# A change to a kernel

A Trainium2 kernel in Tile for eight cores. Each change is traced through the code before it is run; then its result is given, and at the end why.

## The inputs

From the reference program:

~~~python
kernel_name = 'mk_adj_resnorm_d1_adj_512_9267eb'
def setup_float32(seed: int = 0):
    np.random.seed(seed)
    _w = jnp.asarray
    def _rec_inputs():
        import jax
        import jax.numpy as jnp
        _gk = jax.random.key(0)
        x = -0.0002928 + 1 * jax.random.normal(jax.random.fold_in(_gk, 1), (16, 1024, 512), jnp.float32)
        _w = (1.0 + jnp.arange(1024, dtype=jnp.float32)) ** -0.5
        _w = _w / _w.mean()
        _pij = jnp.clip(0.00390625 * _w[:, None] * _w[None, :], 0.0, 1.0)
        _a = jax.random.uniform(jax.random.fold_in(_gk, 2), (1024, 1024)) < _pij
        _af = _a.astype(jnp.float32)
        adj = _af
        return x, adj
    x, adj = _rec_inputs()
    def _L0_gnn_setup():
        import jax, jax.numpy as jnp
        import numpy as np
        B, N, D, H = (4, 2048, 512, 8)
        HD = D // H
        key = jax.random.key(0)
        ks = jax.random.split(key, 10)
        x = jax.random.normal(ks[0], (B, N, D), dtype=jnp.float32)
        adj = (jax.random.uniform(ks[1], (N, N)) < 0.1).astype(jnp.float32)
        s = 1.0 / np.sqrt(D)
        Wq = jax.random.normal(ks[2], (D, D), dtype=jnp.float32) * s
        Wk = jax.random.normal(ks[3], (D, D), dtype=jnp.float32) * s
        Wv = jax.random.normal(ks[4], (D, D), dtype=jnp.float32) * s
        Wo = jax.random.normal(ks[5], (D, D), dtype=jnp.float32) * s
        bq = jnp.zeros((D,), jnp.float32)
        bk = jnp.zeros((D,), jnp.float32)
        bv = jnp.zeros((D,), jnp.float32)
        bo = jnp.zeros((D,), jnp.float32)
        return {'x': x, 'adj': adj, 'Wq': Wq, 'bq': bq, 'Wk': Wk, 'bk': bk, 'Wv': Wv, 'bv': bv, 'Wo': Wo, 'bo': bo}
    _L0_gnn_all = _L0_gnn_setup()
    _L0_gnn_in = {k: v for k, v in _L0_gnn_all.items() if k in ('Wq', 'bq', 'Wk', 'bk', 'Wv', 'bv', 'Wo', 'bo', )}
    del _L0_gnn_all
    return {
        "x": x,
        "adj": adj,
        "L0_gnn_Wq": _L0_gnn_in["Wq"],
        "L0_gnn_bq": _L0_gnn_in["bq"],
        "L0_gnn_Wk": _L0_gnn_in["Wk"],
        "L0_gnn_bk": _L0_gnn_in["bk"],
        "L0_gnn_Wv": _L0_gnn_in["Wv"],
        "L0_gnn_bv": _L0_gnn_in["bv"],
        "L0_gnn_Wo": _L0_gnn_in["Wo"],
        "L0_gnn_bo": _L0_gnn_in["bo"],
    }
def setup_inputs():
    return {k: jnp.asarray(v).astype(jnp.bfloat16) for k, v in setup_float32(0).items()}
~~~

## The kernel

This version passes the check below.

~~~python
import concourse.bass as bass
import concourse.tile as tile
from concourse import mybir
from concourse.kernels.custom_comms.operand import get_peer_info
from concourse.libnrt import PhysicalAddress, logical_to_physical_core_id
from contextlib import ExitStack
import random
BF = mybir.dt.bfloat16
F32 = mybir.dt.float32
ALU = mybir.AluOpType
AF = mybir.ActivationFunctionType
ET = mybir.EngineType
N, D, H, HD = 1024, 512, 8, 64
NB = 2
KT = N // 128
BIG = 3.0e38
TINY = 1.0e-30
EPS = 1e-5
RZ_MIN, RZ_MAX = 1.0e-30, 1.0e20
CHUNKS = ((512, 256, 256), (256, 256, 256, 128, 128))
PT_BUFS = 10
SEED, SPREAD = 697, 0.05
EVAC_ACT = (('K', 0),)
SB0 = 12
ON_ACT = ((1, 6), (1, 7))
BUFS = {"m": 2, "s": 3, "pt": PT_BUFS}
LEAD0, LEAD1, V0, VLEAD, VSTEP, BKEY, OKEY, OSTEP = 1.2, 4, 0.8, 3, 0.5, 2, 2.5, 1.5
GROUPS = [(0, 1), (2, 3), (4, 5), (6, 7)] + [(i,) for i in range(8, 16)]
def input_shard_spec():
    return {"x": (("core_a", "core_b", "hbm"), None, None)}
AT_X = {(0, 0): 3.6, (0, 1): 7.9, (1, 0): 21.0, (1, 1): 23.0}
AT_W = {"K0": 4.1, "Q0": 5.7, "K": 14.4, "Q": 15.6, "V": 9.6, "O": 26.0}
AT_M = (13.2, 19.5)
SMIN, SHUN, HOR = 3, 3, 0
YKEY = 1
def stages(chunks):
    return [(b, p, sum(qs[:i]), qn) for b, qs in enumerate(chunks) for i, qn in enumerate(qs) for p in range(H // 2)]
def plan_tasks():
    tasks = {}
    def add(name, eng, dur, deps, key, alloc=None, free=None, at=0.0, lag=0.0):
        tasks[name] = dict(eng=eng, dur=dur, deps=list(deps), key=key, alloc=alloc, free=free, at=at, lag=lag)
    STAGES = stages(CHUNKS)
    first = {}
    for s, (b, p, q0, qn) in enumerate(STAGES):
        for k in (("K", b, p), ("Q", b, p, q0 // 512), ("V", b)):
            first.setdefault(k, s)
    for (k, b, *a), s in first.items():
        early = s - (LEAD1 if b else LEAD0)
        if k in "KQ":
            for h in range(2) if k == "K" else a[1:]:
                nm = (k, b, a[0], h)
                at = max(AT_X[(b, h)], AT_W[k if a[0] else k + "0"])
                add(nm, "PE", 1.05, [], early + (.1 * h if k == "K" else .05), alloc="m", at=at)
                add((k + "e", *nm[1:]), *(("ACT", .48) if (k, b) in EVAC_ACT else ("DVE", .66)), [nm], s, free="m", at=6.3)
        else:
            for kt in range(KT):
                add(("V", b, kt), "PE", 1.05, [], V0 + .1 * kt if s == 0 else s - VLEAD + VSTEP * kt, alloc="m",
                    at=max(AT_X[(b, kt // 4)], AT_W["V"]))
                add(("Ve", b, kt), "ACT", .478, [("V", b, kt)], s, free="m")
    for h in range(2):
        add(("MP", h), "DVE", 1.135, [], 0, at=AT_M[h])
    add(("B",), "PE", 1.32, [], BKEY, alloc="m", at=AT_W["O"])
    add(("Be",), "DVE", .6, [("B",)], 0, free="m")
    for i in range(4):
        add(("P", i), "POOL", 4.0, [("Be",)], i, at=AT_W["O"] + 7)
    need = {}
    for s, (b, p, q0, qn) in enumerate(STAGES):
        nu, nk = qn // 64, 512 // qn
        for u in range(nu):
            halves = {kt // 4 for kt in range(u * nk, u * nk + nk)}
            add(("S", s, u), "PE", .263, [("Ke", b, p, h) for h in halves] + [("Qe", b, p, q0 // 512)], s, alloc="s")
            add(("X", s, u), "ACT", .904, [("S", s, u)], s + .5, alloc="pt" if u % 2 == 0 else None, free="s")
            if qn < 512:
                add(("M", s, u), "DVE", .6, [("X", s, u), ("MP", q0 // 512)], s + .5)
            elif u % 2:
                add(("M", s, u // 2), "DVE", 1.135, [("X", s, u - 1), ("X", s, u), ("MP", q0 // 512)], s + .5)
        parts = max(1, qn // 256)
        per = qn // 128 // parts
        for part in range(parts):
            add(("AV", s, part), "PE", .54 * per, [("M", s, i) for i in range(nu // 2 if qn == 512 else nu)] + [("Ve", b, kt) for kt in range(KT)],
                s + 1, alloc="m", free="pt" if part == parts - 1 else None)
            add(("R", s, part), "DVE", .09, [("AV", s, part)], s)
            add(("N", s, part), "DVE", .065 + .135 * per, [("R", s, part)], s, free=("m", ("AV", s, part)))
            for j in range(per):
                need.setdefault((b, q0 // 128 + part * per + j), []).append((s, q0 // 128, ("N", s, part)))
    for (b, qt), d in need.items():
        s, qt0, _ = max(d)
        key = s + OKEY + OSTEP * (qt - qt0)
        add(("T", b, qt), "PE", .27, [n for _, _, n in d], key, alloc="m")
        add(("Te", b, qt), "ACT", .48, [("T", b, qt)], 0, free="m")
        final = (b, qt) == (NB - 1, KT - 1)
        add(("O", b, qt), "PE", 1.32 if final else 1.05, [("Te", b, qt), ("P", 2 * b + qt // 4)], key + .01, alloc="m")
        if not final:
            add(("Y", b, qt), "DVE", .6, [("O", b, qt)], s + YKEY, free="m")
        add(("BS", b, qt), "DVE", .6, [("O" if final else "Y", b, qt)], s + YKEY)
        add(("L", b, qt), "DVE", .08, [("BS", b, qt)], s + YKEY)
        done = ("L", b, qt)
        if (b, qt) in ON_ACT:
            done = ("Z", b, qt)
            add(done, *(("ACT", .71) if qt < KT - 1 else ("DVE", .5)), [("L", b, qt)], 0, lag=.9)
        if (b, qt) == (NB - 1, KT - 1):
            for i in range(2):
                add(("F", i), "DVE", 1.2 - .7 * i, [n for n in tasks if n[0] == "N"] + [("F", 0)][:i], 60)
        add(("G", b, qt), "DMA", 4.3 if 8 * b + qt < SB0 else 2.95, [done], 8 * b + qt, lag=3.5 if done[0] == "Z" else 6.5)
    rnd = random.Random(SEED)
    for name, t in tasks.items():
        if name[0] in ("K", "Q", "V", "AV", "T", "O"):
            t["key"] += rnd.uniform(-SPREAD, SPREAD)
    return tasks
def plan_order(tasks, bufs, lat=.13, switch=.11, log=None):
    users, waits, ready = {}, {}, {}
    pend = {"PE": set(), "ACT": set(), "DVE": set(), "POOL": set(), "DMA": set()}
    for n, t in tasks.items():
        waits[n] = len(t["deps"])
        ready[n] = t["at"]
        for d in t["deps"]:
            users.setdefault(d, []).append(n)
        if not t["deps"]:
            pend[t["eng"]].add(n)
    units = [n[1:] for n in tasks if n[0] == "S"]
    s_next = x_next = 0
    clock = {e: 0.0 for e in pend}
    count = {k: 0 for k in bufs}
    freed = {k: {} for k in bufs}
    slot = {}
    rows = False
    order = []
    def free_at(tag, ahead=0):
        i = count[tag] + ahead - bufs[tag]
        return 0.0 if i < 0 else freed[tag].get(i)
    while len(order) < len(tasks):
        best = None
        for e in pend:
            cands = []
            for n in pend[e]:
                if n[0] == "S" and n[1:] != units[s_next] or n[0] == "X" and n[1:] != units[x_next]:
                    continue
                st = max(clock[e], ready[n])
                if tasks[n]["alloc"]:
                    at = free_at(tasks[n]["alloc"])
                    if at is None:
                        continue
                    st = max(st, at)
                cands.append((st, n))
            if cands:
                st = min(c[0] for c in cands)
                if best is None or st < best[0]:
                    best = (st, e, sorted((tasks[n]["key"], n) for t, n in cands if t <= st + 1e-9))
        st, e, now = best
        name = now[0][1]
        if e == "PE":
            sc = [n for _, n in now if n[0] == "S"]
            rest = [n for _, n in now if n[0] != "S"]
            if rest:
                name = rest[0]
            if sc:
                nfree = 0
                while nfree < bufs["s"]:
                    at = free_at("s", nfree)
                    if at is None or at > st:
                        break
                    nfree += 1
                if rows or nfree >= SMIN or not rest or nfree and nfree >= SHUN and clock["ACT"] <= st + HOR:
                    name = sc[0]
        t = tasks[name]
        end = st + t["dur"]
        if e == "PE" and (name[0] == "S") != rows:
            rows = not rows
            end += switch
        clock[e] = end
        order.append(name)
        if log is not None:
            log.append((st, end, e, name))
        pend[e].discard(name)
        s_next = min(s_next + (name[0] == "S"), len(units) - 1)
        x_next = min(x_next + (name[0] == "X"), len(units) - 1)
        if t["alloc"]:
            slot[(t["alloc"], name)] = count[t["alloc"]]
            count[t["alloc"]] += 1
        if t["free"] == "pt":
            for (tag, user), i in slot.items():
                if tag == "pt" and user[1] == name[1]:
                    freed["pt"][i] = end + lat
        elif t["free"]:
            tag, user = t["free"] if isinstance(t["free"], tuple) else (t["free"], t["deps"][0])
            freed[tag][slot[(tag, user)]] = end + lat
        for d in users.get(name, []):
            waits[d] -= 1
            ready[d] = max(ready[d], end + tasks[d]["lag"] + lat)
            if waits[d] == 0:
                pend[tasks[d]["eng"]].add(d)
    return order
def kernel(tc: tile.TileContext, ins: dict, outs: list) -> None:
    nc = tc.nc
    out = outs[0]
    x = ins["x"]
    stage_dram = nc.dram_tensor("stage_dram", [SB0, 8, 128, D], BF, kind="Internal")
    redo_dram = nc.dram_tensor("redo_dram", [8, 128, 16, D], BF, kind="Internal")
    groups = [list(range(8))]
    pid = nc.sync.partition_id()
    STAGES = stages(CHUNKS)
    order = plan_order(plan_tasks(), BUFS)
    with ExitStack() as es:
        P = lambda **k: es.enter_context(tc.tile_pool(**k))
        const = P(name="const", bufs=1)
        work = P(name="work", bufs=3)
        main = es.enter_context(ExitStack())
        pp = main.enter_context(tc.tile_pool(name="pp", bufs=PT_BUFS))
        sps = main.enter_context(tc.tile_pool(name="sps", bufs=3, space=bass.MemoryType.PSUM))
        mps = main.enter_context(tc.tile_pool(name="mps", bufs=2, space=bass.MemoryType.PSUM))
        W = {n: const.tile([128, 4, D], BF, name=n) for n in ("Wv", "Wo")}
        W0 = {n: const.tile([128, 4, 128], BF, name=n + "0") for n in ("Wk", "Wq")}
        W1 = {n: const.tile([128, 4, D - 128], BF, name=n + "1") for n in ("Wk", "Wq")}
        xT = [const.tile([128, 4, N], BF, name=f"xT{b}") for b in range(NB)]
        xb = [const.tile([128, KT, D], BF, name=f"xb{b}") for b in range(NB)]
        mask = const.tile([128, KT, N], BF, name="mask")
        bqk = [const.tile([128, 4], BF, name=f"bqk{i}") for i in range(3)]
        bo_r = const.tile([1, D], BF, name="bo_r")
        ident = const.tile([128, 128], BF, name="ident")
        ones_r = const.tile([1, 128], BF, name="ones_r")
        warm = const.tile([128, 512], BF, name="warm")
        def wload(eng, t, n, c0=0, c1=D):
            eng.dma_start(out=t[:], in_=ins["L0_gnn_" + n][:, c0:c1].rearrange("(c p) n -> p c n", p=128))
        def tload(dst, src, hh):
            nc.sync.dma_start_transpose(out=dst[:, :, hh * 512:(hh + 1) * 512], in_=src[hh * 512:(hh + 1) * 512, :])
        def bload(eng, i, n):
            with nc.allow_non_contiguous_dma(reason="bias columns"):
                eng.dma_start(out=bqk[i][:], in_=ins["L0_gnn_" + n][:].rearrange("(c p) -> p c", p=128))
        nc.gpsimd.memset(warm[:], 0.0)
        for i in range(2):
            nc.sync.dma_start_transpose(out=xT[0][:, :, i * 256:(i + 1) * 256], in_=x[0, i * 256:(i + 1) * 256, :])
        wload(nc.scalar, W0["Wk"], "Wk", 0, 128)
        wload(nc.scalar, W0["Wq"], "Wq", 0, 128)
        bload(nc.scalar, 0, "bq")
        bload(nc.scalar, 1, "bk")
        tload(xT[0], x[0, :, :], 1)
        wload(nc.sync, W["Wv"], "Wv")
        tload(mask, ins["adj"], 0)
        wload(nc.sync, W1["Wk"], "Wk", 128, D)
        wload(nc.sync, W1["Wq"], "Wq", 128, D)
        tload(mask, ins["adj"], 1)
        tload(xT[1], x[1, :, :], 0)
        tload(xT[1], x[1, :, :], 1)
        wload(nc.sync, W["Wo"], "Wo")
        bload(nc.sync, 2, "bv")
        nc.sync.dma_start(out=bo_r[:], in_=ins["L0_gnn_bo"][:].unsqueeze(0))
        for b in range(NB):
            for hh in range(2):
                nc.sync.dma_start(out=xb[b][:, hh * 4:hh * 4 + 4, :],
                                  in_=x[b, hh * 512:hh * 512 + 512, :].rearrange("(t p) d -> p t d", p=128))
        lim = const.tile([128, KT], F32, name="lim")
        deg = const.tile([128, KT, 8], BF, name="deg")
        ones_c = const.tile([128, 1], BF, name="ones_c")
        nc.gpsimd.memset(ones_c[:], 1.0)
        bqk_f = const.tile([128, 2, 4], F32, name="bqk_f")
        nc.gpsimd.memset(ones_r[:], 1.0)
        mhalf = const.tile([128, 1], F32, name="mhalf")
        nc.gpsimd.memset(mhalf[:], -0.5)
        nc.gpsimd.memset(ident[:], 0.0)
        nc.gpsimd.affine_select(out=ident[:], in_=ident[:], pattern=[[-1, 128]], compare_op=ALU.not_equal,
                                fill=1.0, base=0, channel_multiplier=1)
        V = [const.tile([128, KT, H, 65], BF, name=f"V{b}") for b in range(NB)]
        for b in range(NB):
            nc.gpsimd.memset(V[b][:, :, :, 64:65], 1.0)
        rz_all = const.tile([128, NB * KT, H], F32, name="rz_all")
        qT, kT, attn = {}, {}, {}
        arrive = const.tile([128, 16 - SB0, 8, D], BF, name="arrive")
        cB = const.tile([128, D], BF, name="cB")
        safe = const.tile([128, 2], F32, name="safe")
        safe8 = const.tile([128, 8, 2], F32, name="safe8")
        held = {}
        def bank(name):
            held[name] = t = mps.tile([128, 512], F32, name="m", tag="m")
            return t
        def do_MP(hh):
            nc.vector.tensor_scalar(mask[:, :, hh * 512:(hh + 1) * 512], mask[:, :, hh * 512:(hh + 1) * 512],
                                    BIG, TINY, op0=ALU.mult, op1=ALU.max)
        def proj(w, name, b, p, h):
            store, tag = (kT, "kT") if w == "Wk" else (qT, "qT")
            if (b, p) not in store:
                store[(b, p)] = work.tile([128, N], BF, name=tag, tag=tag, bufs=5)
            ps = bank(name)
            n = 256 if (b, p, h) == (0, 0, 0) else 512
            for t in range(0, 512, n):
                for c in range(4):
                    nc.tensor.matmul(ps[:, t:t + n], lhsT=(W0[w][:, c, :] if p == 0 else W1[w][:, c, (p - 1) * 128:p * 128]),
                                     rhs=xT[b][:, c, h * 512 + t:h * 512 + t + n], start=c == 0, stop=c == 3)
        def do_K(b, p, h):
            proj("Wk", ("K", b, p, h), b, p, h)
        def do_Q(b, p, h):
            proj("Wq", ("Q", b, p, h), b, p, h)
        def evac(t, i, name, k, b, p, h):
            ps, to = held.pop(name), t[:, h * 512:(h + 1) * 512]
            if (k, b) in EVAC_ACT:
                nc.scalar.activation(to, ps[:], AF.Identity, bias=bqk_f[:, i, p:p + 1])
            else:
                nc.vector.tensor_scalar(to, ps[:], bqk_f[:, i, p:p + 1], None, op0=ALU.add)
        def do_Ke(b, p, h):
            evac(kT[(b, p)], 1, ("K", b, p, h), "K", b, p, h)
        def do_Qe(b, p, h):
            evac(qT[(b, p)], 0, ("Q", b, p, h), "Q", b, p, h)
        def do_V(b, kt):
            ps = bank(("V", b, kt))
            for c in range(4):
                nc.tensor.matmul(ps[:], lhsT=xT[b][:, c, kt * 128:(kt + 1) * 128], rhs=W["Wv"][:, c, :],
                                 start=c == 0, stop=c == 3)
        def do_Ve(b, kt):
            nc.scalar.activation(V[b][:, kt, :, 0:64], held.pop(("V", b, kt))[:].rearrange("p (h d) -> p h d", h=H), AF.Copy)
        def do_B():
            ps = bank(("B",))
            for c in range(4):
                nc.tensor.matmul(ps[:], lhsT=bqk[2][:, c:c + 1].to_broadcast([128, 128]), rhs=W["Wo"][:, c, :],
                                 start=c == 0, stop=False)
            nc.tensor.matmul(ps[:], lhsT=ones_r[:], rhs=bo_r[:], start=False, stop=True)
        def do_Be():
            nc.vector.tensor_copy(cB[:], held.pop(("B",))[:])
        def do_P(i):
            xs = xb[i // 2][:, i % 2 * 4:i % 2 * 4 + 4, :]
            nc.gpsimd.tensor_tensor(xs, xs, cB[:].unsqueeze(1).to_broadcast([128, 4, D]), op=ALU.add)
        def count_load(t):
            held[("adj", t)] = arow = work.tile([128, N], BF, name="arow", tag="arow", bufs=2)
            nc.sync.dma_start(out=arow[:], in_=ins["adj"][t * 128:(t + 1) * 128, :])
        def count(t):
            arow = held.pop(("adj", t))
            w = N // 2
            while w >= 8:
                nc.gpsimd.tensor_tensor(arow[:, 0:w] if w > 8 else deg[:, t, :], arow[:, 0:w], arow[:, w:2 * w], op=ALU.add)
                w //= 2
        ptiles = {}
        def do_S(s, u):
            b, p, q0, qn = STAGES[s]
            held[("S", s, u)] = ps = sps.tile([128, 2, 512], F32, name="s", tag="s")
            nk = 512 // qn
            for i in range(nk):
                kt = u * nk + i
                for h in range(2):
                    nc.tensor.matmul(ps[:, h, i * qn:(i + 1) * qn],
                                     lhsT=kT[(b, p)][h * 64:(h + 1) * 64, kt * 128:(kt + 1) * 128],
                                     rhs=qT[(b, p)][h * 64:(h + 1) * 64, q0:q0 + qn], start=True, stop=True)
        def do_X(s, u):
            if u % 2 == 0:
                ptiles[(s, u // 2)] = pp.tile([128, 2, 2, 512], BF, name="pt", tag="pt")
            nc.scalar.activation(ptiles[(s, u // 2)][:, u % 2, :, :], held.pop(("S", s, u))[:], AF.Exp, scale=0.125)
        def do_M(s, up):
            b, p, q0, qn = STAGES[s]
            if qn == 512:
                pt = ptiles[(s, up)]
                m = mask[:, 2 * up:2 * up + 2, q0:q0 + 512].unsqueeze(2).to_broadcast([128, 2, 2, 512])
                nc.vector.tensor_tensor(pt[:], pt[:], m, op=ALU.min)
            else:
                nk, u = 512 // qn, up
                m = mask[:, u * nk:u * nk + nk, q0:q0 + qn].unsqueeze(1).to_broadcast([128, 2, nk, qn])
                v = ptiles[(s, u // 2)][:, u % 2, :, :].rearrange("p h (k q) -> p h k q", k=nk)
                nc.vector.tensor_tensor(v, v, m, op=ALU.min)
        def do_AV(s, part):
            b, p, q0, qn = STAGES[s]
            held[("AV", s, part)] = ps = mps.tile([128, 2, 2, 65], F32, name="m", tag="m")
            nk = 512 // qn
            for j in range(min(2, qn // 128)):
                q = (part * 2 + j) * 128
                for h in range(2):
                    for kt in range(KT):
                        u, i = kt // nk, kt % nk
                        nc.tensor.matmul(ps[:, j, h, :], lhsT=ptiles[(s, u // 2)][:, u % 2, h, i * qn + q:i * qn + q + 128],
                                         rhs=V[b][:, kt, 2 * p + h, :], start=kt == 0, stop=kt == KT - 1)
        def rz_of(s, part):
            b, p, q0, qn = STAGES[s]
            t = b * KT + q0 // 128 + part * 2
            return rz_all[:, t:t + min(2, qn // 128), 2 * p:2 * p + 2]
        def do_R(s, part):
            nj = min(2, STAGES[s][3] // 128)
            nc.vector.reciprocal(rz_of(s, part), held[("AV", s, part)][:, 0:nj, :, 64])
        def do_N(s, part):
            b, p, q0, qn = STAGES[s]
            ps = held.pop(("AV", s, part))
            qt = q0 // 128 + part * 2
            if (b, qt // 2) not in attn:
                attn[(b, qt // 2)] = work.tile([128, 2, D], BF, name="attn", tag="attn", bufs=6)
            nj = min(2, qn // 128)
            at = attn[(b, qt // 2)][:, qt % 2:qt % 2 + nj, p * 128:(p + 1) * 128]
            nc.vector.tensor_tensor(at.rearrange("p j (h d) -> p j h d", h=2), ps[:, 0:nj, :, 0:64],
                                    rz_of(s, part).unsqueeze(3).to_broadcast([128, nj, 2, 64]), op=ALU.mult)
        def do_T(b, qt):
            held[("T", b, qt)] = tp = mps.tile([128, 4, 128], BF, name="m", tag="m")
            for p in range(4):
                nc.tensor.transpose(tp[:, p, :], attn[(b, qt // 2)][:, qt % 2, p * 128:(p + 1) * 128], ident[:])
        def do_Te(b, qt):
            held[("aT", b, qt)] = aT = work.tile([128, 4, 128], BF, name="aT", tag="aT", bufs=3)
            nc.scalar.activation(aT[:], held.pop(("T", b, qt))[:], AF.Copy)
        def do_O(b, qt):
            aT = held.pop(("aT", b, qt))
            ps = bank(("O", b, qt))
            final = (b, qt) == (NB - 1, KT - 1)
            if final:
                nc.tensor.matmul(ps[:], lhsT=ident[:], rhs=xb[b][:, qt, :], start=True, stop=False)
                held[("Y", b, qt)] = held.pop(("O", b, qt))
            for p in range(4):
                nc.tensor.matmul(ps[:], lhsT=aT[:, p, :], rhs=W["Wo"][:, p, :], start=p == 0 and not final, stop=p == 3)
        def do_Y(b, qt):
            held[("Y", b, qt)] = y = work.tile([128, D], F32, name="y", tag="y", bufs=3)
            nc.vector.tensor_tensor(y[:], held.pop(("O", b, qt))[:], xb[b][:, qt, :], op=ALU.add)
        with tc.collective(replica_groups=groups, shared_outs=[stage_dram[:, :, :, :], arrive[:], safe8[:], redo_dram[:, :, :, :]],
                           sems=len(GROUPS) + 2) as cc:
            def do_BS(b, qt):
                held[("BS", b, qt)] = st = work.tile([128, 6], F32, name="st", tag="st")
                nc.vector.bn_stats(st[:], held[("Y", b, qt)][:])
            def do_L(b, qt):
                y, st = held.pop(("Y", b, qt)), held.pop(("BS", b, qt))
                mv = work.tile([128, 2], F32, name="mv", tag="mv")
                nc.vector.bn_aggr(mv[:], st[:])
                rs = work.tile([128, 3], F32, name="rs", tag="rs")
                nc.gpsimd.tensor_scalar_add(rs[:, 1:2], mv[:, 1:2], EPS)
                nc.gpsimd.tensor_tensor(rs[:, 0:1], rs[:, 1:2], mhalf[:], op=ALU.pow)
                o = work.tile([128, D], BF, name="o", tag="o", bufs=4)
                if (b, qt) in ON_ACT:
                    if qt < KT - 1:
                        nc.gpsimd.tensor_scalar(rs[:, 2:3], mv[:, 0:1], rs[:, 0:1], -1.0, op0=ALU.mult, op1=ALU.mult)
                    held[("L", b, qt)] = (y, mv, rs, o)
                    if (b, qt) == (NB - 1, KT - 1):
                        held["last"] = True
                        share_flags()
                else:
                    nc.gpsimd.tensor_scalar(o[:], y[:], mv[:, 0:1], rs[:, 0:1], op0=ALU.subtract, op1=ALU.mult)
                    send(b * 8 + qt, o)
            def do_Z(b, qt):
                y, mv, rs, o = held.pop(("L", b, qt))
                if qt < KT - 1:
                    nc.scalar.activation(o[:], y[:], AF.Identity, scale=rs[:, 0:1], bias=rs[:, 2:3])
                else:
                    nc.vector.tensor_scalar(o[:], y[:], mv[:, 0:1], rs[:, 0:1], op0=ALU.subtract, op1=ALU.mult)
                send(b * 8 + qt, o)
            def do_F(i):
                if i == 0:
                    nc.vector.tensor_reduce(lim[:], deg[:], axis=mybir.AxisListType.X, op=ALU.max)
                    nc.vector.tensor_scalar(lim[:], lim[:], 1.0, -BIG, op0=ALU.min, op1=ALU.mult)
                    nc.vector.tensor_scalar(lim[:], lim[:], BIG, RZ_MAX, op0=ALU.add, op1=ALU.max)
                n = NB * KT - 1
                rz = rz_all[:, 0:n, :] if i == 0 else rz_all[:, n:, :]
                ok = work.tile([128, n if i == 0 else 1, H], F32, name=f"ok{i}", bufs=1)
                for t0, t1 in ((0, KT), (KT, n)) if i == 0 else ((n, n + 1),):
                    o0 = t0 if i == 0 else 0
                    nc.vector.tensor_tensor(ok[:, o0:o0 + t1 - t0, :], rz_all[:, t0:t1, :],
                                            lim[:, t0 % KT:t0 % KT + t1 - t0].unsqueeze(2).to_broadcast([128, t1 - t0, H]),
                                            op=ALU.is_le)
                nc.vector.scalar_tensor_tensor(ok[:], rz, RZ_MIN, ok[:], op0=ALU.is_ge, op1=ALU.mult)
                nc.vector.tensor_reduce(safe[:, i:i + 1], ok[:].rearrange("p t h -> p (t h)"), axis=mybir.AxisListType.X,
                                        op=ALU.min)
                held["flags"] = i
                share_flags()
            def share_flags():
                if held.get("flags") == 1 and "last" in held and "shared" not in held:
                    held["shared"] = True
                    cc.remote_dma_broadcast_einops(safe8[:], safe[:], remote_sem=cc.sems[len(GROUPS)],
                                                   repeat="R p f -> S p R f")
                    cc.wait_inc(cc.sems[len(GROUPS)], 16, acquire=[safe8[:]])
            def send(i, o):
                ship(i, i // 8, i % 8, o)
                k = held["ships"] = held.get("ships", -1) + 1
                if k < KT:
                    count_load(k)
                if 0 < k <= KT:
                    count(k - 1)
            def ship(i, b, t, o):
                gi = [k for k, g in enumerate(GROUPS) if i in g][0]
                nc.sync.dma_start(out=out[b, t * 128:(t + 1) * 128, :], in_=o[:], cond=pid == 0)
                for arm in tc.SwitchCoreId([ET.Pool], n=256):
                    r = arm.logical % 8
                    phys0 = logical_to_physical_core_id(arm.logical - r, arm.node_id_4)
                    dst = PhysicalAddress.from_phys(phys0, node_id=arm.node_id_4)
                    if r:
                        info = get_peer_info(arm.pa, dst)
                        to = stage_dram[i, r, :, :] if i < SB0 else arrive[:, i - SB0, r, :]
                        cc.remote_dma(to, o[:], remote_sem=cc.sems[gi], pid=info.peer_pid,
                                      routing_id=info.peer_routing_id, dma_engine_mask=info.peer_dma_mask)
                    else:
                        if i == 0:
                            cc.wait_entry_barrier(synchronizes=[stage_dram[:, :, :, :], arrive[:]])
                        if i == GROUPS[gi][-1]:
                            tot = 0
                            for rr in range(1, 8):
                                src = PhysicalAddress.from_phys(
                                    logical_to_physical_core_id(arm.logical + rr, arm.node_id_4), node_id=arm.node_id_4)
                                tot += bin(get_peer_info(src, arm.pa).peer_dma_mask).count("1")
                            g = GROUPS[gi]
                            cc.wait_inc(cc.sems[gi], len(g) * tot, acquire=[
                                stage_dram[g[0]:g[-1] + 1, :, :, :] if i < SB0 else arrive[:, g[0] - SB0:g[-1] - SB0 + 1, :, :]])
                if i == GROUPS[gi][-1]:
                    for ii in GROUPS[gi]:
                        t = ii % 8
                        dst = out[:, t * 128:(t + 1) * 128, :].rearrange("(r b) p d -> b p r d", b=2)[b][:, 1:8, :]
                        src = (stage_dram[ii, 1:8, :, :].rearrange("r p d -> p r d") if ii < SB0 else arrive[:, ii - SB0, 1:8, :])
                        nc.sync.dma_start(out=dst, in_=src, cond=pid == 0)
            def redo():
                with ExitStack() as rs:
                    R = lambda **k: rs.enter_context(tc.tile_pool(**k))
                    sb = R(name="redo_sb", bufs=2)
                    wide = R(name="redo_wide", bufs=2, space=bass.MemoryType.PSUM)
                    mid = R(name="redo_mid", bufs=2, space=bass.MemoryType.PSUM)
                    fin = mask[:].rearrange("p (b t) (u d) -> p b (t u) d", b=NB, u=2)
                    for b in range(NB):
                        at = sb.tile([128, KT, D], BF, name="at", tag="at", bufs=1)
                        for p in range(H // 2):
                            kq = []
                            for w, i in (("Wk", 1), ("Wq", 0)):
                                t = sb.tile([128, N], BF, name=w, tag=w, bufs=1)
                                for h in range(2):
                                    ps = mid.tile([128, 512], F32, name="o", tag="o")
                                    for c in range(4):
                                        nc.tensor.matmul(ps[:], lhsT=(W0[w][:, c, :] if p == 0 else
                                                                      W1[w][:, c, (p - 1) * 128:p * 128]),
                                                         rhs=xT[b][:, c, h * 512:(h + 1) * 512], start=c == 0, stop=c == 3)
                                    nc.vector.tensor_scalar(t[:, h * 512:(h + 1) * 512], ps[:], bqk_f[:, i, p:p + 1], None,
                                                            op0=ALU.add)
                                kq.append(t)
                            for qt in range(KT):
                                arow = sb.tile([128, N], BF, name="arow", tag="arow")
                                nc.sync.dma_start(out=arow[:], in_=ins["adj"][qt * 128:(qt + 1) * 128, :])
                                pen = sb.tile([128, N], F32, name="pen", tag="pen", bufs=1)
                                nc.vector.tensor_scalar(pen[:], arow[:], -1.0, 1.0e9, op0=ALU.add, op1=ALU.mult)
                                for h in range(2):
                                    ps = wide.tile([128, N], F32, name="sc", tag="sc")
                                    for c in range(2):
                                        nc.tensor.matmul(ps[:, c * 512:(c + 1) * 512],
                                                         lhsT=kq[1][h * 64:(h + 1) * 64, qt * 128:(qt + 1) * 128],
                                                         rhs=kq[0][h * 64:(h + 1) * 64, c * 512:(c + 1) * 512],
                                                         start=True, stop=True)
                                    sc = sb.tile([128, N], F32, name="sc", tag="sc", bufs=1)
                                    nc.vector.scalar_tensor_tensor(sc[:], ps[:], 0.125, pen[:], op0=ALU.mult, op1=ALU.add)
                                    st = sb.tile([128, 4], F32, name="st", tag="st")
                                    nc.vector.tensor_reduce(st[:, 0:1], sc[:], axis=mybir.AxisListType.X, op=ALU.max)
                                    nc.vector.tensor_scalar(sc[:], sc[:], st[:, 0:1], None, op0=ALU.subtract)
                                    ex = sb.tile([128, N], BF, name="ex", tag="ex", bufs=1)
                                    nc.scalar.activation(ex[:], sc[:], AF.Exp, accum_out=st[:, 1:2])
                                    nc.vector.reciprocal(st[:, 2:3], st[:, 1:2])
                                    tp = mid.tile([128, KT, 128], BF, name="tp", tag="tp", bufs=1)
                                    for kt in range(KT):
                                        nc.tensor.transpose(tp[:, kt, :], ex[:, kt * 128:(kt + 1) * 128], ident[:])
                                    eT = sb.tile([128, KT, 128], BF, name="eT", tag="eT", bufs=1)
                                    nc.vector.tensor_copy(eT[:], tp[:])
                                    av = mid.tile([128, 512], F32, name="o", tag="o")
                                    for kt in range(KT):
                                        nc.tensor.matmul(av[:, 0:64], lhsT=eT[:, kt, :], rhs=V[b][:, kt, 2 * p + h, 0:64],
                                                         start=kt == 0, stop=kt == KT - 1)
                                    nc.vector.tensor_scalar(at[:, qt, (2 * p + h) * 64:(2 * p + h + 1) * 64], av[:, 0:64],
                                                            st[:, 2:3], None, op0=ALU.mult)
                        for qt in range(KT):
                            tp = mid.tile([128, KT, 128], BF, name="tp", tag="tp", bufs=1)
                            for c in range(4):
                                nc.tensor.transpose(tp[:, c, :], at[:, qt, c * 128:(c + 1) * 128], ident[:])
                            aT = sb.tile([128, 4, 128], BF, name="aT", tag="aT")
                            nc.vector.tensor_copy(aT[:], tp[:, 0:4, :])
                            ps = mid.tile([128, 512], F32, name="o", tag="o")
                            for c in range(4):
                                nc.tensor.matmul(ps[:], lhsT=aT[:, c, :], rhs=W["Wo"][:, c, :], start=c == 0, stop=c == 3)
                            y = sb.tile([128, D], F32, name="y", tag="y", bufs=1)
                            nc.vector.tensor_tensor(y[:], ps[:], xb[b][:, qt, :], op=ALU.add)
                            bs = sb.tile([128, 6], F32, name="bs", tag="bs")
                            nc.vector.bn_stats(bs[:], y[:])
                            mv = sb.tile([128, 4], F32, name="mv", tag="mv")
                            nc.vector.bn_aggr(mv[:, 0:2], bs[:])
                            nc.gpsimd.tensor_scalar_add(mv[:, 2:3], mv[:, 1:2], EPS)
                            nc.gpsimd.tensor_tensor(mv[:, 3:4], mv[:, 2:3], mhalf[:], op=ALU.pow)
                            nc.vector.tensor_scalar(fin[:, b, qt, :], y[:], mv[:, 0:1], mv[:, 3:4], op0=ALU.subtract,
                                                    op1=ALU.mult)
                    flat = mask[:].rearrange("p k (u d) -> p (k u) d", u=2)
                    for b in range(NB):
                        nc.sync.dma_start(out=out[b, :, :].rearrange("(t p) d -> p t d", p=128),
                                          in_=flat[:, b * KT:(b + 1) * KT, :], cond=pid == 0)
                    for arm in tc.SwitchCoreId([ET.Pool], n=256):
                        r = arm.logical % 8
                        home = PhysicalAddress.from_phys(logical_to_physical_core_id(arm.logical - r, arm.node_id_4),
                                                         node_id=arm.node_id_4)
                        if r:
                            info = get_peer_info(arm.pa, home)
                            cc.remote_dma(redo_dram[r, :, :, :], flat, remote_sem=cc.sems[len(GROUPS) + 1],
                                          pid=info.peer_pid, routing_id=info.peer_routing_id,
                                          dma_engine_mask=info.peer_dma_mask)
                        else:
                            tot = 0
                            for rr in range(1, 8):
                                src = PhysicalAddress.from_phys(
                                    logical_to_physical_core_id(arm.logical + rr, arm.node_id_4), node_id=arm.node_id_4)
                                tot += bin(get_peer_info(src, arm.pa).peer_dma_mask).count("1")
                            cc.wait_entry_barrier(synchronizes=[redo_dram[:, :, :, :]])
                            cc.wait_inc(cc.sems[len(GROUPS) + 1], tot, acquire=[redo_dram[:, :, :, :]])
                    for r in range(1, 8):
                        for b in range(NB):
                            nc.sync.dma_start(out=out[2 * r + b, :, :].rearrange("(t p) d -> p t d", p=128),
                                              in_=redo_dram[r, :, b * KT:(b + 1) * KT, :], cond=pid == 0)
            with tc.manual_schedule(engines={ET.PE, ET.Activation, ET.DVE, ET.Pool}):
                wps = mps.tile([128, 512], F32, name="m", tag="m")
                for i in range(8):
                    nc.tensor.matmul(wps[:], lhsT=warm[:, 0:128], rhs=warm[:], start=True, stop=True)
                for i in range(2):
                    nc.vector.tensor_copy(bqk_f[:, i, :], bqk[i][:])
                do = {k[3:]: f for k, f in locals().items() if k.startswith("do_")}
                for name in order:
                    if name[0] in do:
                        do[name[0]](*name[1:])
                s1 = work.tile([128, 1], BF, name="s1", bufs=1)
                nc.vector.tensor_reduce(s1[:], safe8[:].rearrange("p r f -> p (r f)"), axis=mybir.AxisListType.X, op=ALU.min)
                ps = mps.tile([128, 512], F32, name="m", tag="m")
                nc.tensor.matmul(ps[0:1, 0:1], lhsT=s1[:], rhs=ones_c[:], start=True, stop=True)
                nbad = work.tile([1, 1], mybir.dt.int32, name="nbad", bufs=1)
                nc.vector.tensor_scalar(nbad[:], ps[0:1, 0:1], -1.0, 128.0, op0=ALU.mult, op1=ALU.add)
            main.close()
            bad = nc.values_load(nbad[0:1, 0:1], min_val=0, max_val=128)
            with tc.If(bad > 0):
                redo()
~~~

## The check

Each version is built for the chip and then run in the instruction-level simulator with its race detector on. The run must end, and the outputs must be finite and agree with the reference within bounds. A version can fail by a data race, a semaphore race, a deadlock, NaN or inf, wrong values, a read of memory that it has not written, or a refusal by the build. The simulator fills memory that was never written with NaN and refuses most reads of bytes that still belong to an earlier tile. Tile gives a tile its slot at its first write; tiles of one tag take their slots in the order in which the code first writes them, while other ready work may be reordered; a deadlock over slots is found when the kernel is built.

## Change 1, to the kernel above

~~~diff
--- before.py
+++ after.py
@@ -33,6 +33,7 @@
 AT_M = (13.2, 19.5)
 SMIN, SHUN, HOR = 3, 3, 0
 YKEY = 1
+FKEY, FIN = .6, "ACT"
 def stages(chunks):
     return [(b, p, sum(qs[:i]), qn) for b, qs in enumerate(chunks) for i, qn in enumerate(qs) for p in range(H // 2)]
 def plan_tasks():
@@ -86,18 +87,24 @@
     for (b, qt), d in need.items():
         s, qt0, _ = max(d)
         key = s + OKEY + OSTEP * (qt - qt0)
-        add(("T", b, qt), "PE", .27, [n for _, _, n in d], key, alloc="m")
-        add(("Te", b, qt), "ACT", .48, [("T", b, qt)], 0, free="m")
         final = (b, qt) == (NB - 1, KT - 1)
-        add(("O", b, qt), "PE", 1.32 if final else 1.05, [("Te", b, qt), ("P", 2 * b + qt // 4)], key + .01, alloc="m")
+        if final:
+            key = s + FKEY
+        add(("T", b, qt), "PE", .2 if final else .27, [n for _, _, n in sorted(d)][:3 if final else 4], key, alloc="m")
+        add(("Te", b, qt), *((FIN, .38) if final else ("ACT", .48)), [("T", b, qt)], s if final else 0, free="m")
+        add(("O", b, qt), "PE", 1.05, [("Te", b, qt), ("P", 2 * b + qt // 4)], key + .01, alloc="m")
+        if final:
+            add(("T2",), "PE", .07, [n for _, _, n in sorted(d)][3:], 0, alloc="m")
+            add(("T2e",), "DVE", .2, [("T2",)], 0, free="m")
+            add(("O2",), "PE", .263, [("O", b, qt), ("T2e",)], 0)
         if not final:
             add(("Y", b, qt), "DVE", .6, [("O", b, qt)], s + YKEY, free="m")
-        add(("BS", b, qt), "DVE", .6, [("O" if final else "Y", b, qt)], s + YKEY)
-        add(("L", b, qt), "DVE", .08, [("BS", b, qt)], s + YKEY)
+        add(("BS", b, qt), "DVE", .6, [("O2",) if final else ("Y", b, qt)], s + YKEY)
+        add(("L", b, qt), "DVE", .15, [("BS", b, qt)], s + YKEY)
         done = ("L", b, qt)
         if (b, qt) in ON_ACT:
             done = ("Z", b, qt)
-            add(done, *(("ACT", .71) if qt < KT - 1 else ("DVE", .5)), [("L", b, qt)], 0, lag=.9)
+            add(done, *(("ACT", .71) if qt < KT - 1 else ("DVE", .5)), [("L", b, qt)], 0, lag=.75)
         if (b, qt) == (NB - 1, KT - 1):
             for i in range(2):
                 add(("F", i), "DVE", 1.2 - .7 * i, [n for n in tasks if n[0] == "N"] + [("F", 0)][:i], 60)
@@ -382,19 +389,33 @@
                                     rz_of(s, part).unsqueeze(3).to_broadcast([128, nj, 2, 64]), op=ALU.mult)
         def do_T(b, qt):
             held[("T", b, qt)] = tp = mps.tile([128, 4, 128], BF, name="m", tag="m")
-            for p in range(4):
+            for p in range(3 if (b, qt) == (NB - 1, KT - 1) else 4):
                 nc.tensor.transpose(tp[:, p, :], attn[(b, qt // 2)][:, qt % 2, p * 128:(p + 1) * 128], ident[:])
         def do_Te(b, qt):
             held[("aT", b, qt)] = aT = work.tile([128, 4, 128], BF, name="aT", tag="aT", bufs=3)
-            nc.scalar.activation(aT[:], held.pop(("T", b, qt))[:], AF.Copy)
+            tp = held.pop(("T", b, qt))
+            if (b, qt) != (NB - 1, KT - 1):
+                nc.scalar.activation(aT[:], tp[:], AF.Copy)
+            elif FIN == "ACT":
+                nc.scalar.activation(aT[:, 0:3, :], tp[:, 0:3, :], AF.Copy)
+            else:
+                nc.vector.tensor_copy(aT[:, 0:3, :], tp[:, 0:3, :])
+        def do_T2():
+            held["T2"] = tp = mps.tile([128, 4, 128], BF, name="m", tag="m")
+            nc.tensor.transpose(tp[:, 3, :], attn[(NB - 1, KT // 2 - 1)][:, 1, 3 * 128:], ident[:])
+        def do_T2e():
+            nc.vector.tensor_copy(held["aT", NB - 1, KT - 1][:, 3, :], held.pop("T2")[:, 3, :])
+        def do_O2():
+            nc.tensor.matmul(held[("Y", NB - 1, KT - 1)][:], lhsT=held.pop(("aT", NB - 1, KT - 1))[:, 3, :],
+                             rhs=W["Wo"][:, 3, :], start=False, stop=True)
         def do_O(b, qt):
-            aT = held.pop(("aT", b, qt))
+            final = (b, qt) == (NB - 1, KT - 1)
+            aT = held[("aT", b, qt)] if final else held.pop(("aT", b, qt))
             ps = bank(("O", b, qt))
-            final = (b, qt) == (NB - 1, KT - 1)
             if final:
                 nc.tensor.matmul(ps[:], lhsT=ident[:], rhs=xb[b][:, qt, :], start=True, stop=False)
                 held[("Y", b, qt)] = held.pop(("O", b, qt))
-            for p in range(4):
+            for p in range(3 if final else 4):
                 nc.tensor.matmul(ps[:], lhsT=aT[:, p, :], rhs=W["Wo"][:, p, :], start=p == 0 and not final, stop=p == 3)
         def do_Y(b, qt):
             held[("Y", b, qt)] = y = work.tile([128, D], F32, name="y", tag="y", bufs=3)
@@ -409,7 +430,7 @@
                 mv = work.tile([128, 2], F32, name="mv", tag="mv")
                 nc.vector.bn_aggr(mv[:], st[:])
                 rs = work.tile([128, 3], F32, name="rs", tag="rs")
-                nc.gpsimd.tensor_scalar_add(rs[:, 1:2], mv[:, 1:2], EPS)
+                (nc.vector if (b, qt) in ON_ACT else nc.gpsimd).tensor_scalar_add(rs[:, 1:2], mv[:, 1:2], EPS)
                 nc.gpsimd.tensor_tensor(rs[:, 0:1], rs[:, 1:2], mhalf[:], op=ALU.pow)
                 o = work.tile([128, D], BF, name="o", tag="o", bufs=4)
                 if (b, qt) in ON_ACT:
~~~

### Trace

Step 1. Hunks in order.
- Constants `FKEY, FIN = .6, "ACT"`: a plan key and an engine name.
- `plan_tasks`: for tile (1,7), T takes three N results. New tasks T2, T2e and O2 appear. T and O get key s+.6, BS waits on O2, and the L duration and Z lag change. Tag m is touched.
- `do_T`, `do_Te`, `do_O`: the final tile handles blocks 0..2 only. New `do_T2`, `do_T2e`, `do_O2` handle block 3. They touch PSUM tag m, the SBUF tile aT and `held`.
- `do_L`: the eps add moves to VectorE for tiles in `ON_ACT`. It touches rs and mv.

Step 2. Do the slices of `sorted(d)` name the right heads? CHUNKS gives 3·4 stages for b=0 and 5·4 for b=1, so stages run 0..31. Tile (1,7) lies in the chunk with q0=896 and qn=128, stages 28..31 with p=0..3. Each stage has parts=1 and per=1, so d holds four entries with distinct s. `[:3]` is N28, N29, N30, and `[3:]` is N31. Every other tile also has four entries, so `[:4]` drops nothing.

`do_T` reads columns 0..383 of `attn[(1,3)][:,1]`, written by N28..N30. `do_T2` reads `3 * 128:` of `attn[(1, 3)][:, 1]`, written by N31. Both sources are written first.

Step 3. Are the names dispatched? `do = {k[3:]: f ...}` picks up T2, T2e and O2, and `do[name[0]](*name[1:])` passes no arguments for one-element names. The jitter loop tests name[0] against K, Q, V, AV, T, O. T2 and O2 are not in that tuple, so the number and order of random draws stay the same. Ties in `sorted` compare strings first, and "T2" differs from every other first element. In the "pt" loop, `user[1]` is evaluated only when tag is "pt", so ("T2",) is never indexed.

Step 4. `held` keys. Te stores ("aT",1,7). O reads it without popping when final, T2e reads `held["aT", NB - 1, KT - 1]`, which is the same tuple, and O2 pops it. O moves its bank to ("Y",1,7), where O2 writes and BS and L later read.

T2e has no planned dependence on Te. Could it be emitted first and raise a KeyError? T2e needs N31 and then T2. Te needs only N30, with T at key 31.6 against AV31's 32. Te precedes it by more than a microsecond in the planned times of step 6.

Step 5. Unwritten bytes. T writes tp blocks 0..2 and Te reads `tp[:, 0:3, :]`. T2 writes block 3 of its own bank and T2e reads only block 3. aT blocks 0..2 come from ScalarE and block 3 from VectorE. O reads 0..2 and O2 reads 3. No unwritten element is read.

The transposes keep bf16 out for bf16 in, as the Trainium skill's PSUM page requires, with aligned even runs. Reading bf16 from PSUM is legal on both engines.

Step 6. The planner's slot rule is the sharp place. `free_at` demands `freed["m"][i-2]`, and the final O is never freed. With O at index k, only k+1 can follow in the plan. T2 needs an m slot and depends on AV31. Order T, AV31, O, T2 works. Order T, O, AV31, T2 leaves T2 without a slot and `st, e, now = best` unpacks None. Which order arises?

Set X(30,1)'s end at 0.
- M(30,1) runs .13 to .73, and AV30 runs from .86 to about 1.4.
- R30 runs near 1.53 to 1.62, and N30 ends near 1.95.
- T starts near 2.08 and ends near 2.28, or .11 later with a switch.
- Te is ready at 2.4, ends near 2.8, and O is ready near 2.9 to 3.0.
- X(31,1) ends at 1.81. M(31,1) starts about 1.95 and ends near 2.55 to 2.66. AV31 is ready near 2.7 to 2.8.

AV31 then starts first by about .2 and runs to about 3.3. O takes index k after T's bank is freed by Te. R31 and N31 end near 3.9, and T2 starts after O at about 4.4 on the bank that AV31 freed.

Step 7. Can something delay M(31,1) by more than .2? Y, BS and L of (1,6) have key 28, ahead of M's 31.5. N27 ends roughly 2.06 after X(27,1), four stages before the end, so that chain falls mostly before time 0. Z(1,6) on ScalarE, with key 0, can go before X(31,1) only if it is ready by about .9. That would push AV31 past O. The margin is narrow and the exact float schedule cannot be completed by hand. It depends on fixed seeds, so the plan either works on every build or on none. This stays open as the main doubt.

Step 8. Real slots under the expected order: T, AV31, O, T2, then the tail `ps`. T2 waits for N31 to release AV31's bank, and N31 is already ahead of it in the order. The tail `ps` may need O's bank, released after Z(1,7) reads y. Z is emitted on VectorE before the s1 reduce, so that wait is met. TensorE's O2 waits for T2e on VectorE, which waits for T2, earlier on TensorE. No cycle appears.

Step 9. Accumulation across O and O2. The identity matmul has start=True. Blocks 0..2 use start=False with stop False, since `stop=p == 3` is never reached. O2 adds with start=False, stop=True. Between them T2 clears written-bits, but only in its own bank, as the Trainium skill's PSUM page says of a transpose and of the zero region. Two live m tiles occupy two banks, so O's bits survive and block 3 is added. All four blocks and the residual enter exactly once.

Step 10. BS follows O2 in the plan through `("O2",) if final`, and it reads the same bank that O2 wrote, so the tracked dependence orders it. The tail reads y in PSUM from VectorE alone, and no GpSimd instruction touches y for (1,7).

Step 11. `do_L`. VectorE writes rs column 1 from mv, just after `bn_aggr` on the same queue. The Vector page says the pipeline drain alone does not make such a read safe, but mv is a tracked tile, so a wait is generated. GpSimd then reads rs for the power, a tracked cross-engine dependence. Operands are [128,1] fp32 in SBUF, which is legal.

Step 12. Flags and sends. `share_flags` still needs F1 and L(1,7), in either order. F0 waits on all N results. `send` runs from Z(1,7) as before, and group 15 is a single tile, so its wait count is untouched. The plan's small time shifts can move other tasks, but every emitted dependence is still tracked.

Step 13. Weighing. Data flow, written-bits, slots and names close. The riskiest new access is O2's late accumulation into O's bank, closed by `start=False` with T2 in its own bank. The remaining risk is the planner finding no slot for T2, which would stop the build; the hand times favour AV31 before O. A pass is expected.

Verdict before the run: it passes the check (chance of passing: 77 in 100).

### Result

The version passed the check.

## Why change 1 passed

A near version was refused by the build:

~~~text
AssertionError: tensor_scalar on nc.gpsimd: op0=add and op1=pow must each be one of bypass, add, subtract, mult, max, min, is_equal, is_gt, is_ge, is_le, is_lt, the Pool engine's TENSOR_SCALAR op set (neuron-cc: NCC_IXCG966 "Instruction engine check failed (Pool)"; a bit-vector op pair is a Vector-engine-only form there, NCC_IBIR766). not_equal and the bit-vector ops run on nc.vector.tensor_scalar; divide, pow, mod and abs_max on neither engine's tensor_scalar
~~~

From that version to this one:

~~~diff
--- before.py
+++ after.py
@@ -101,9 +101,9 @@
             add(("Y", b, qt), "DVE", .6, [("O", b, qt)], s + YKEY, free="m")
         add(("BS", b, qt), "DVE", .6, [("O2",) if final else ("Y", b, qt)], s + YKEY)
-        add(("L", b, qt), "DVE", .08, [("BS", b, qt)], s + YKEY)
+        add(("L", b, qt), "DVE", .15, [("BS", b, qt)], s + YKEY)
         done = ("L", b, qt)
         if (b, qt) in ON_ACT:
             done = ("Z", b, qt)
-            add(done, *(("ACT", .71) if qt < KT - 1 else ("DVE", .5)), [("L", b, qt)], 0, lag=.7)
+            add(done, *(("ACT", .71) if qt < KT - 1 else ("DVE", .5)), [("L", b, qt)], 0, lag=.75)
         if (b, qt) == (NB - 1, KT - 1):
             for i in range(2):
@@ -431,5 +431,6 @@
                 nc.vector.bn_aggr(mv[:], st[:])
                 rs = work.tile([128, 3], F32, name="rs", tag="rs")
-                nc.gpsimd.tensor_scalar(rs[:, 0:1], mv[:, 1:2], EPS, -0.5, op0=ALU.add, op1=ALU.pow)
+                (nc.vector if (b, qt) in ON_ACT else nc.gpsimd).tensor_scalar_add(rs[:, 1:2], mv[:, 1:2], EPS)
+                nc.gpsimd.tensor_tensor(rs[:, 0:1], rs[:, 1:2], mhalf[:], op=ALU.pow)
                 o = work.tile([128, D], BF, name="o", tag="o", bufs=4)
                 if (b, qt) in ON_ACT:
~~~

The easiest place to break was the power in `do_L`. The near version computed it in one instruction, `nc.gpsimd.tensor_scalar(rs[:, 0:1], mv[:, 1:2], EPS, -0.5, op0=ALU.add, op1=ALU.pow)`. The build's message names exactly that pair: `add` is in Pool's TENSOR_SCALAR set, `pow` is not. The deciding rule comes from that message.

This version splits the work. `tensor_scalar_add(rs[:, 1:2], mv[:, 1:2], EPS)` uses only `add`, on VectorE for tiles in `ON_ACT` and on GpSimd otherwise. The power stays in `nc.gpsimd.tensor_tensor(rs[:, 0:1], rs[:, 1:2], mhalf[:], op=ALU.pow)`, a different instruction. The build accepted it here and in the earlier kernel, and `mhalf` holds -0.5 from its memset.

The split final projection holds too. O opens its bank with the identity matmul, `start=True`, and adds blocks 0..2. O2 adds block 3 with `start=False, stop=True`. T2 transposes into its own m bank, so by the PSUM page its clearing of written-bits stays away from O's sums. The plan also found a slot for T2, since `order` was completed. The near version's schedule with `lag=.7` was not shown to run.

On a chip. No chip run of this version is shown, and a pass in the simulator leaves that open.

The trace in hindsight. Step 9 carried the forecast for the arithmetic, with steps 2, 5 and 10 on sources and reads. Two details slip. Step 1 gives O the key s+.6, where the code has `key + .01`, so s+.61 before the jitter. Step 6 leaves out M(31,0), which is ready when X(31,0) ends near .90 and holds VectorE from about 1.03 to 1.63. On step 6's own assumptions R30 then runs about 1.63 to 1.72, N30 ends about 2.05, T runs about 2.18 to 2.38 and O is ready about 3.02. M(31,1) runs about 2.05 to 2.65, so AV31 is ready about 2.78. AV31 is still first by about .24, so the order the step reaches is unchanged.

The doubt left open in step 7, whether the planner runs out of m slots, is settled by the pass: the plan completed. Step 7 was a guess from estimated times.

A gap remains in step 11: it closes on operand shape and memory, "[128,1] fp32 in SBUF, which is legal", and never tests whether `ALU.pow` is allowed in the GpSimd instruction used. That is the point on which the near version was refused; in change 1 the line with the power is unchanged from the kernel that passes, so the gap cost nothing here.

To carry over. When a change fuses or splits scalar arithmetic on GpSimd, check each ALU op against the set of that exact instruction: the message bars `pow` from `tensor_scalar`, while the build here accepts it in `tensor_tensor`.
